# A change to a kernel

A Trainium2 kernel in Tile for eight cores. Each change is traced through the code before it is run; then its result is given, and at the end why.

## The inputs

From the reference program:

~~~python
kernel_name = 'mk_adaln_d1_jaxref_r4_f7cf9a'
~~~

The reference program's inputs, by name, type and shape, before any split over the cores:

~~~text
L0_attn_x: bfloat16 [4, 1024, 512]
L0_attn_ln1_g: bfloat16 [512]
L0_attn_ln1_b: bfloat16 [512]
L0_attn_ln2_g: bfloat16 [512]
L0_attn_ln2_b: bfloat16 [512]
L0_attn_tm_w: bfloat16 [512]
L0_attn_tm_u: bfloat16 [512]
L0_attn_tm_mu_r: bfloat16 [512]
L0_attn_tm_mu_k: bfloat16 [512]
L0_attn_tm_mu_v: bfloat16 [512]
L0_attn_tm_Wr: bfloat16 [512, 512]
L0_attn_tm_Wk: bfloat16 [512, 512]
L0_attn_tm_Wv: bfloat16 [512, 512]
L0_attn_tm_Wout: bfloat16 [512, 512]
L0_attn_cm_mu_r: bfloat16 [512]
L0_attn_cm_mu_k: bfloat16 [512]
L0_attn_cm_Wr: bfloat16 [512, 512]
L0_attn_cm_Wk: bfloat16 [512, 512]
L0_attn_cm_Wv: bfloat16 [512, 512]
L0_ffn_Wr: bfloat16 [8, 512]
L0_ffn_Wg: bfloat16 [8, 352, 512]
L0_ffn_Wu: bfloat16 [8, 352, 512]
L0_ffn_Wd: bfloat16 [8, 512, 352]
L0_ffn_Wsg: bfloat16 [704, 512]
L0_ffn_Wsu: bfloat16 [704, 512]
L0_ffn_Wsd: bfloat16 [512, 704]
L0_c: bfloat16 [4, 512]
L0_wmod: bfloat16 [512, 3072]
~~~

## The kernel

This version passes the check below. Parts that the changes do not touch are left out, as marked.

~~~python
import concourse.bass as bass
import concourse.tile as tile
from concourse import mybir
from concourse.libnrt import PhysicalAddress
from concourse.replica_groups import get_dma_mask_from_physical, logical_to_physical_core_id
BF = mybir.dt.bfloat16
F16 = mybir.dt.float16
F32 = mybir.dt.float32
I32 = mybir.dt.int32
U16 = mybir.dt.uint16
ALU = mybir.AluOpType
ACTF = mybir.ActivationFunctionType
AXX = mybir.AxisListType.X
ET = mybir.EngineType
AX = ("core_a", "core_b", "hbm")
AB = ("core_a", "core_b")
EPS = 1e-5
GROUPS = [list(range(8))]
R = 126
FT = [(0, 128), (128, 128), (256, 96)]
TW = ("tm_Wr", "tm_Wk", "tm_Wv", "tm_Wout", "cm_Wr", "cm_Wk", "cm_Wv")
def input_shard_spec():
    s = {"L0_attn_x": (AB, None, None)}
    for w in TW:
        s["L0_attn_" + w] = (AB, "hbm")
    for w in ("Wg", "Wu", "Wd"):
        s["L0_ffn_" + w] = (AX, None, None)
    s["L0_ffn_Wsg"] = ("hbm", AB)
    s["L0_ffn_Wsu"] = ("hbm", AB)
    s["L0_ffn_Wsd"] = (AB, "hbm")
    return s
def kernel(tc, ins, outs):
    nc = tc.nc
    out = outs[0]
    A = lambda n: ins["L0_attn_" + n]
    Fw = lambda n: ins["L0_ffn_" + n]
    V, S, G, PE, SP = nc.vector, nc.scalar, nc.gpsimd, nc.tensor, nc.sync
    import contextlib
    es = contextlib.ExitStack()
    with es:
        pool = lambda n, b=1: es.enter_context(tc.sbuf_pool(name=n, bufs=b))
        cp, wp, ap_, kp = pool("const"), pool("wts"), pool("act"), pool("work", 2)
        ps = es.enter_context(tc.psum_pool(name="ps", bufs=3))
        pt_cm = tc.psum_pool(name="pt", bufs=1)
        pt = pt_cm.__enter__()
        ep_cm = tc.sbuf_pool(name="early", bufs=1)
        ep = ep_cm.__enter__()
        mm = lambda: ps.tile([128, 512], F32, tag="mm", name="mm")
        ma = lambda: pt.tile([128, 512], F32, tag="ma", name="ma", bufs=2)
        tq = lambda: pt.tile([128, 1024], BF, tag="ma", name="tq", bufs=2)
        mb = lambda: pt.tile([128, 512], F32, tag="mb", name="mb", bufs=1)
        tp = lambda: pt.tile([128, 1024], BF, tag="tp", name="tp", bufs=2)
        man = contextlib.ExitStack()
        man.enter_context(tc.manual_schedule(engines={ET.PE, ET.Activation, ET.DVE, ET.Pool}))
        big = lambda i: ap_.tile([128, 4112], BF, tag=f"big{i}", name=f"big{i}")
        nat1 = ep.tile([128, 1792], BF, tag="nat", name="nat1")[:].rearrange("p (i n) -> p i n", i=7)
# ... lines 57 to 60 left out
        S.dma_start(out=wm[:, :, 512:1024], in_=wmod[:, :, 512:1024])
        S.dma_start(out=wm[:, :, 0:512], in_=wmod[:, :, 0:512])
        vrowA = kp.tile([6, 512], BF, tag="r2", name="vrowA")
        vrowB = kp.tile([12, 512], BF, tag="t2", name="vrowB")
        cown = kp.tile([1, 512], BF, tag="z", name="cown")
        xhr = kp.tile([2, 512], BF, tag="z", name="xhr")
        call = kp.tile([4, 512], BF, tag="t2", name="call")
        pid = nc.sync.partition_id()
        SP.dma_start(out=cown[:], in_=ins["L0_c"][bass.ds(pid // 2, 1), :])
        x_sb = ap_.tile([128, 4, 512], BF, name="x_sb")
# ... lines 71 to 81 left out
        ns = ap_.tile([128, 2052], BF, tag="xa", name="ns")
# ... lines 83 to 88 left out
        wms = ep.tile([128, 4, 256], BF, name="wms")
        SP.dma_start(out=wms[:], in_=wmod[:, :, bass.ds(pid * 256 + 1024, 256)])
        natm = ep.tile([88, 2, 4, 512], BF, name="natm")
        for i, w in enumerate(("Wg", "Wu")):
            SP.dma_start(out=natm[:, i], in_=Fw(w)[0, :, :].rearrange("(a p) n -> p a n", p=88))
        zerob = cp.tile([128, 128], BF, name="zerob")
        G.memset(zerob[:], 0.0)
        ident = cp.tile([128, 128], BF, name="ident")
# ... lines 97 to 102 left out
        mhalf = cp.tile([128, 8], F32, name="mhalf")
        G.memset(mhalf[:], -0.5)
        onesm = cp.tile([128, 128], BF, name="onesm")
        G.memset(onesm[:], 1.0 / 512)
        mtab = cp.tile([128, 8, 5], F32, name="mtab")
# ... lines 108 to 111 left out
        masks = cp.tile([128, 5], F32, name="masks")
# ... lines 113 to 117 left out
        s_bc = ep.tile([128, 512], BF, name="s_bc")
        a_bc = ep.tile([128, 512], BF, name="a_bc")
        onesb = cp.tile([128, 128], BF, name="onesb")
        G.memset(onesb[:], 1.0)
        tri = cp.tile([128, 128], BF, name="tri")
# ... lines 123 to 126 left out
        iota8 = cp.tile([128, 8], F32, name="iota8")
        io(iota8[:], [[1, 8]], base=0, channel_multiplier=0)
        it16 = cp.tile([128, 8, 16], F16, name="it16")
        io(it16[:], [[0, 8], [1, 16]], base=0, channel_multiplier=0)
        it64 = cp.tile([128, 64], F16, name="it64")
        io(it64[:], [[16, 64]], base=0, channel_multiplier=0)
        val4 = cp.tile([128, 2], F32, name="val4")
        io(val4[:], [[512, 2]], base=0, channel_multiplier=4)
        ebase = cp.tile([128, 16], F32, name="ebase")
        G.memset(ebase[:], 2.718281828459045)
        pidx = cp.tile([128, 1], I32, name="pidx")
        io(pidx[:], [[0, 1]], base=0, channel_multiplier=1)
        plo = cp.tile([128, 2], I32, name="plo")
        plof = cp.tile([128, 2], F32, name="plof")
        Qm = cp.tile([128, 128], F16, name="Qm")
        R8 = cp.tile([128, 8], F32, name="R8")
        def consts_v():
            V.tensor_scalar(plo[:, 0:1], pidx[:], 15, None, ALU.bitwise_and)
            V.tensor_scalar(plo[:, 1:2], pidx[:], 4, None, ALU.arith_shift_right)
            V.tensor_copy(plof[:], plo[:])
            V.tensor_scalar(Qm[:], it16[:].rearrange("p a b -> p (a b)"), plof[:, 0:1], None, ALU.is_equal)
            V.tensor_scalar(R8[:], iota8[:], plof[:, 1:2], None, ALU.is_equal)
        src1 = ep.tile([128, 3, 256], BF, name="src1")
        src2 = ep.tile([128, 1024], BF, name="src2")
        src3 = ep.tile([128, 1096], BF, name="src3")
        src4 = wp.tile([128, 2848], BF, name="src4")
        src5 = wp.tile([128, 1536], BF, name="src5")
        dst1 = wp.tile([128, 8, 768], BF, name="dst1")
        dst2 = wp.tile([128, 8, 1024], BF, name="dst2")
        dst3 = wp.tile([128, 8, 1096], BF, name="dst3")
        dst4 = wp.tile([128, 8, 2848], BF, name="dst4")
        dst5 = wp.tile([128, 8, 1536], BF, name="dst5")
        def fill(n, t):
            p = t()
            for _ in range(n):
                PE.matmul(p[:], zerob[:], x_sb[:, 0, :], start=True, stop=True)
        def src_1():
            p = tp()
            for i in range(3):
                for j in range(2):
                    PE.transpose(p[:, (i * 2 + j) * 128:(i * 2 + j + 1) * 128], nat1[:, i, j * 128:(j + 1) * 128], ident[:])
            S.copy(src1[:].rearrange("p a b -> p (a b)"), p[:, 0:768])
        def src_2():
            p = tp()
            for i in range(4):
                for j in range(2):
                    PE.transpose(p[:, (i * 2 + j) * 128:(i * 2 + j + 1) * 128], nat1[:, 3 + i, j * 128:(j + 1) * 128], ident[:])
            S.copy(src2[:], p[:])
            return load_natd()
        def load_natd():
            t = ep.tile([128, 1792], BF, tag="nat", name="natd")[:, 0:1408].rearrange("p (a n) -> p a n", a=4)
            SP.dma_start(out=t, in_=Fw("Wd")[0, :, :].rearrange("(a p) n -> p a n", p=128))
            return t
# ... lines 180 to 192 left out
        def src_3c(p, q, pm):
            S.copy(src3[:, 0:704], p[:, 0:704])
            S.copy(src3[:, 704:960], q[:, 0:256])
            S.copy(src3[0:96, 960:1088], q[0:96, 256:384])
            S.copy(src3[:, 1088:1096], pm[:, 0:8])
        def src_4(i, k2_, eng):
            p = tp()
            for kk in range(2):
                k = k2_ * 2 + kk
                for a in range(4):
                    PE.transpose(p[:, kk * 352 + a * 88:kk * 352 + (a + 1) * 88], natm[:, i, a, k * 128:(k + 1) * 128], ident[0:88, 0:88])
            (S.copy if eng == "S" else V.tensor_copy)(src4[:, i * 1408 + k2_ * 704:i * 1408 + (k2_ + 1) * 704], p[:, 0:704])
        def src_5(f, eng):
            f0, fn = FT[f]
            p = tp()
            for dt in range(4):
                PE.transpose(p[0:fn, dt * 128:(dt + 1) * 128], natd[:, dt, f0:f0 + fn], ident[:])
            (S.copy if eng == "S" else V.tensor_copy)(src5[0:fn, f * 512:(f + 1) * 512], p[0:fn, 0:512])
# ... lines 211 to 213 left out
        warm = cp.tile([128, 1], F32, name="warm")
        S.activation(warm[:], mhalf[:, 0:1], ACTF.Sigmoid)
        src_1()
        ccol = cp.tile([128, 4, 5], F32, name="ccol")
        vcA = cp.tile([128, 4, 6], F32, name="vcA")
        xhc = cp.tile([128, 4, 2], F32, name="xhc")
        vcB = cp.tile([128, 4, 4], F32, name="vcB")
        wrT = cp.tile([128, 4, 8], BF, name="wrT")
        def c_own():
            pv = tp()
            for k in range(4):
                PE.transpose(pv[:, 2 * k:2 * k + 1], cown[:, k * 128:(k + 1) * 128], ident[0:1, 0:1])
            V.tensor_copy(ccol[:, :, 4], pv[:, 0:8:2])
            S.activation(sg[:, :, 4], ccol[:, :, 4], ACTF.Sigmoid)
            V.tensor_mul(sc[:, :, 4], sg[:, :, 4], ccol[:, :, 4])
            V.tensor_copy(scb[:], sc[:, :, 4:5].to_broadcast([128, 4, 128]))
        def c_all():
            pv = tp()
            for k in range(4):
                PE.transpose(pv[:, 4 * k:4 * k + 4], call[:, k * 128:(k + 1) * 128], ident[0:4, 0:4])
            V.tensor_copy(ccol[:, :, 0:4], pv[:, 0:16].rearrange("p (k v) -> p k v", k=4))
            S.activation(sg[:, :, 0:4], ccol[:, :, 0:4], ACTF.Sigmoid)
            V.tensor_mul(sc[:, :, 0:4], sg[:, :, 0:4], ccol[:, :, 0:4])
        def vecs_a():
            pv = tp()
            for k in range(4):
                PE.transpose(pv[:, k * 6:k * 6 + 6], vrowA[:, k * 128:(k + 1) * 128], ident[0:6, 0:6])
            V.tensor_copy(vcA[:], pv[:, 0:24].rearrange("p (k v) -> p k v", k=4))
            V.tensor_scalar(ub[:], vcA[:, :, 5], 18.420680743952367, None, ALU.add)
        def halo_cols():
            pv = tp()
            for k in range(4):
                PE.transpose(pv[:, k * 2:k * 2 + 2], xhr[:, k * 128:(k + 1) * 128], ident[0:2, 0:2])
            V.tensor_copy(xhc[:], pv[:, 0:8].rearrange("p (k v) -> p k v", k=4))
        def vecs_b():
            pv = tp()
            for k in range(4):
                PE.transpose(pv[:, k * 12:k * 12 + 12], vrowB[:, k * 128:(k + 1) * 128], ident[0:12, 0:12])
            V.tensor_copy(vcB[:], pv[:, 0:48].rearrange("p (k v) -> p k v", k=4)[:, :, 0:4])
            V.tensor_copy(wrT[:], pv[:, 0:48].rearrange("p (k v) -> p k v", k=4)[:, :, 4:12])
        def vc(name, k):
            if name in vecA:
                i = vecA.index(name)
                return vcA[:, k, i:i + 1]
            i = vecB.index(name)
            return vcB[:, k, i:i + 1]
        ub = cp.tile([128, 4], F32, name="ub")
        def lhs1(w, ct, dt):
            o = w * 256 + (ct % 2) * 128
            return dst1[:, dt * 2 + ct // 2, o:o + 128]
        def lhs2(w, ct, dt):
            o = w * 256 + (ct % 2) * 128
            return dst2[:, dt * 2 + ct // 2, o:o + 128]
        def row2(w, ct):
            o = w * 256 + (ct % 2) * 128
            return dst2[:, ct // 2:8:2, o:o + 128]
        r4 = lambda p: p[:].rearrange("p (a b) -> p a b", a=4)
        cc_cm = tc.collective(replica_groups=GROUPS, shared_outs=[dst1[:], dst2[:], dst3[:], dst4[:], dst5[:]], sems=10)
        cc1 = cc_cm.__enter__()
        def gather(i, d, s_):
            sap = s_[:].rearrange("p a b -> p (a b)") if len(s_.shape) == 3 else s_[:]
            inc = cc1.remote_dma_broadcast_einops(d[:], sap, remote_sem=cc1.sems[i], repeat="R p f -> S p R f",
                                                  local_sem=cc1.sems[5 + i])
            cc1.wait_inc(cc1.sems[5 + i], G.remote_dma_broadcast_local_sem_inc, acquire_for_writing=[s_[:]])
            cc1.wait_inc(cc1.sems[i], inc, acquire=[d[:]])
        gather(0, dst1, src1)
        sg = cp.tile([128, 4, 5], F32, name="sg")
        sc = cp.tile([128, 4, 5], BF, name="sc")
        scb = cp.tile([128, 4, 128], BF, name="scb")
        def mod_row(src):
            p = mm()
            for k in range(4):
                PE.matmul(p[:], scb[:, k, :], src[:, k, :], start=(k == 0), stop=(k == 3))
            return p
        def mod_cols():
            pv = tp()
            for i, t in enumerate((s_bc, a_bc)):
                for k in range(4):
                    PE.transpose(pv[:, (i * 4 + k) * 2:(i * 4 + k) * 2 + 1], t[0:1, k * 128:(k + 1) * 128], ident[0:1, 0:1])
            V.tensor_copy(mcol[:, 0:8], pv[:, 0:16:2])
        def newstat():
            mv = kp.tile([128, 2, 2], F32, tag="mv", bufs=4, name="mv")
            rs = kp.tile([128, 2], F32, tag="rs", bufs=4, name="rs")
            return mv, rs
        def bn(st_, u, src):
            st = kp.tile([128, 6], F32, tag="st", bufs=6, name="st")
            V.bn_stats(st[:], src)
            V.bn_aggr(st_[0][:, u, :], st[:])
        def powr(dst, src, n):
            G.tensor_scalar(dst, src, EPS, None, ALU.add)
            G.tensor_tensor(dst, dst, mhalf[:, 0:n], ALU.pow)
        def rstd(st_):
            powr(st_[1][:], st_[0][:, :, 1], 2)
        def apply(st_, u, dst, src, eng):
            mv, rs = st_
            if eng == "S":
                nm = kp.tile([128, 1], F32, tag="nm", bufs=4, name="nm")
                V.scalar_tensor_tensor(nm[:], mv[:, u, 0:1], -1.0, rs[:, u:u + 1], ALU.mult, ALU.mult)
                S.activation(dst, src, ACTF.Identity, bias=nm[:], scale=rs[:, u:u + 1])
            else:
                V.tensor_scalar(dst, src, mv[:, u, 0:1], rs[:, u:u + 1], ALU.subtract, ALU.mult)
        class Halo:
            def __init__(self, src, n):
                self.src, self.n = src, n
            def sums(self):
                n = self.n
                e = kp.tile([128, 4, 4], F32, tag="he", name="he")[:, :, 0:2 * n]
                hl = kp.tile([128, 2, 4, 4], BF, tag="hl", name="hl")[:, :, :, 0:2 * n]
                V.tensor_copy(e[:, :, 0:n], self.src)
                V.tensor_mul(e[:, :, n:2 * n], self.src, self.src)
                V.tensor_copy(hl[:, 0], e)
                V.tensor_sub(hl[:, 1], e, hl[:, 0])
                self.hl = hl
            def sums_pe(self):
                n = self.n
                self.p = mm()
                for i in range(2):
                    for k in range(4):
                        PE.matmul(self.p[:, 0:2 * n], onesm[:], self.hl[:, i, k, :], start=(i == 0 and k == 0), stop=(i == 1 and k == 3))
            def stat(self):
                n = self.n
                self.m = kp.tile([128, 4], F32, tag="hm_", name="hm_")
                V.tensor_copy(self.m[:, 0:2 * n], self.p[:, 0:2 * n])
                q = kp.tile([128, 2], F32, tag="hq", name="hq")
                V.tensor_mul(q[:, 0:n], self.m[:, 0:n], self.m[:, 0:n])
                V.tensor_sub(q[:, 0:n], self.m[:, n:2 * n], q[:, 0:n])
                powr(q[:, 0:n], q[:, 0:n], n)
                self.q = q
                z = kp.tile([128, 4, 2], F32, tag="hz", name="hz")
                V.tensor_sub(z[:, :, 0:n], self.src, self.m[:, 0:n].unsqueeze(1).to_broadcast([128, 4, n]))
                self.z = z
            def out(self, dst, sc_, of_):
                n, z = self.n, self.z
                V.tensor_mul(z[:, :, 0:n], z[:, :, 0:n], self.q[:, 0:n].unsqueeze(1).to_broadcast([128, 4, n]))
                V.tensor_mul(z[:, :, 0:n], z[:, :, 0:n], sc_.to_broadcast([128, 4, n]))
                V.tensor_add(dst, z[:, :, 0:n], of_.to_broadcast([128, 4, n]))
        def transposed(pz, z, u):
            for k in range(4):
                PE.transpose(pz[:, k * 256 + u * 128:k * 256 + (u + 1) * 128], z[:, k * 128:(k + 1) * 128], ident[:])
        h_sb = ap_.tile([128, 4, 512], BF, tag="h_sb", name="h_sb")
        hT = ap_.tile([128, 4, 514], BF, tag="hT", name="hT")
        xa = ap_.tile([128, 2052], BF, tag="xa", name="xa")[:, 0:2048].rearrange("p (t d) -> p t d", t=4)
        h2T = ap_.tile([128, 2052], BF, tag="h2T", name="h2T")[:].rearrange("p (k n) -> p k n", k=4)
        hraw = cp.tile([128, 4, 2], F32, name="hraw")
        zt2 = lambda: kp.tile([128, 2, 512], BF, tag="z", name="z", bufs=2)
        zt = cp.tile([128, 4, 2], F32, name="zt")
        xah = cp.tile([128, 4, 1], F32, name="xah")
        zh = cp.tile([128, 4, 1], F32, name="zh")
        hz_ = lambda g: h_sb[:, 2 * g:2 * g + 2, :]
        def evac(dst, pz, sc_, of_):
            for k in range(4):
                S.activation(dst(k), pz[:, k * 256:(k + 1) * 256], ACTF.Identity, bias=of_(k), scale=sc_(k))
        def mixes(dsts, srcT, mus, lo, n, soff, ways):
            dl = kp.tile([128, 4, 258], BF, tag="dl", name="dl")
            cur = [srcT[:, k, lo + soff:lo + soff + n] for k in range(4)]
            prv = [srcT[:, k, lo + soff - 1:lo + soff - 1 + n] for k in range(4)]
            def one(i, k):
                d, mu, way = dsts[i], mus[i], ways[i]
                if i == 0:
                    V.tensor_sub(dl[:, k, 0:n], cur[k], prv[k])
                if way == "G":
                    S.activation(d[:, k, lo:lo + n], dl[:, k, 0:n], ACTF.Identity, scale=vc(mu, k))
                    G.tensor_tensor(d[:, k, lo:lo + n], d[:, k, lo:lo + n], prv[k], ALU.add)
                elif way == "S":
                    S.activation(d[:, k, lo:lo + n], dl[:, k, 0:n], ACTF.Identity, scale=vc(mu, k))
                    V.tensor_add(d[:, k, lo:lo + n], d[:, k, lo:lo + n], prv[k])
                else:
                    V.scalar_tensor_tensor(d[:, k, lo:lo + n], dl[:, k, 0:n], vc(mu, k), prv[k], ALU.mult, ALU.add)
            return [[(lambda i=i, k=k: one(i, k)) for k in range(4)] for i in range(len(dsts))]
        def run(l):
            for f in l:
                f()
        def rkv_pe(g, dt):
            lo, n = (0, 257) if g == 0 else (257, 256)
            pr, pk, pv_ = mm(), mm(), ma() if g == 0 and dt in (1, 2) else mb()
            for w, p, src in ((1, pk, xk), (0, pr, xr), (2, pv_, xv)):
                for ct in range(4):
                    PE.matmul(p[:, 0:n], lhs1(w, ct, dt), src[:, ct, lo:lo + n], start=(ct == 0), stop=(ct == 3))
            return pr, pk, pv_
        def rkv_post(g, dt, ps_):
            lo, n = (0, 257) if g == 0 else (257, 256)
            pr, pk, pv_ = ps_
            ks_ = kp.tile([128, 257], BF, tag="sk", name="sk")
            S.activation(ks_[:, 0:n], pk[:, 0:n], ACTF.Sigmoid, bias=ub[:, dt:dt + 1])
            rs_ = kp.tile([128, 257], BF, tag="sr", name="sr")
            S.activation(rs_[:, 0:n], pr[:, 0:n], ACTF.Sigmoid)
            vs_ = kp.tile([128, 257], BF, tag="sv", name="sv")
            V.tensor_mul(vs_[:, 0:n], pv_[:, 0:n], ks_[:, 0:n])
            V.tensor_mul(rw[:, dt, lo:lo + n], vs_[:, 0:n], rs_[:, 0:n])
        def rkv(g, dt):
            rkv_post(g, dt, rkv_pe(g, dt))
        def wout(g):
            pp = []
            for u in range(2):
                tt = g * 2 + u
                p = ma()
                PE.matmul(p[:], ident[:], h_sb[:, tt, :], start=True, stop=False)
                for ct in range(4):
                    PE.matmul(r4(p), rw[:, ct, 1 + tt * 128:129 + tt * 128], row2(0, ct), start=False, stop=(ct == 3))
                pp.append(p)
            return pp
        def wout_halo():
            p = mm()
            for dt in range(4):
                for ct in range(4):
                    PE.matmul(p[:, dt:dt + 1], lhs2(0, ct, dt), rw[:, ct, 0:1], start=(ct == 0), stop=(ct == 3))
            V.tensor_add(xah[:, :, 0], hraw[:, :, 1], p[:, 0:4])
        ga = cp.tile([128, 512], BF, name="ga")
        gb = cp.tile([128, 512], BF, name="gb")
        def late_a():
            mr = cp.tile([128, 8, 2, 4], F32, name="mr")
            V.tensor_mul(mr[:], dst3[:, :, 1088:1096].rearrange("p r (t b) -> p r t b", t=2),
                         masks[:, 1:5].unsqueeze(1).unsqueeze(1).to_broadcast([128, 8, 2, 4]))
            mv_ = cp.tile([128, 16], F32, name="mvl")
# ... lines 428 to 430 left out
            gs = cp.tile([128, 16], F32, name="gs")
# ... lines 432 to 436 left out
            V.tensor_copy(mcol[:, 16:20], mv_[:, 12:16])
            return mv_
        def late_dg(mv_, o):
            dgs = []
            for k in range(4):
                dg = kp.tile([128, 128], BF, tag="dA", name="dg", bufs=4)
                V.tensor_scalar(dg[:], ident[:], mv_[:, o + k:o + k + 1], None, ALU.mult)
                dgs.append(dg)
            return dgs
        def late_row(dst, dgs):
            p = mm()
            for k in range(4):
                PE.matmul(p[:, k * 128:(k + 1) * 128], onesb[:], dgs[k][:], start=True, stop=True)
            S.copy(dst[:], p[:])
        k2 = ap_.tile([128, 4, 514], BF, tag="hT", name="k2")
        def s2_base(g):
            for tt in (2 * g, 2 * g + 1):
                G.tensor_tensor(xa[:, tt, :], xa[:, tt, :], ga[:], ALU.mult)
                G.tensor_tensor(xa[:, tt, :], xa[:, tt, :], x_sb[:, tt, :], ALU.add)
        def s2_k(g, dt):
            lo = g * 256
            p = mm()
            for ct in range(4):
                PE.matmul(p[:, 0:256], lhs2(2, ct, dt), xk[:, ct, lo:lo + 256], start=(ct == 0), stop=(ct == 3))
            rk = kp.tile([128, 256], BF, tag="rk", name="rk")
            S.activation(rk[:], p[:, 0:256], ACTF.Relu)
            V.tensor_mul(k2[:, dt, lo:lo + 256], rk[:], rk[:])
        def s2_r(tt):
            p = mm()
            for ct in range(4):
                PE.matmul(r4(p), xr[:, ct, tt * 128:(tt + 1) * 128], row2(1, ct), start=(ct == 0), stop=(ct == 3))
            r2 = kp.tile([128, 512], BF, tag="r2", name="r2")
            S.activation(r2[:], p[:], ACTF.Sigmoid)
            V.tensor_mul(r2[:], r2[:], ga[:])
            return r2
        def s2_v(tt, r2):
            p = mm()
            for ct in range(4):
                PE.matmul(r4(p), k2[:, ct, tt * 128:(tt + 1) * 128], row2(3, ct), start=(ct == 0), stop=(ct == 3))
            t = kp.tile([128, 512], BF, tag="t2", name="t2")
            V.tensor_mul(t[:], p[:], r2[:])
            V.tensor_add(x1[:, tt, :], t[:], xa[:, tt, :])
        rt = [dict(), dict()]
        t_ = lambda g, shape, dt_, name: ap_.tile(shape, dt_, name=f"{name}{g}")
        def r_logits(g):
            p = mm()
            for u in range(2):
                for k in range(4):
                    PE.matmul(p[:, u * 8:u * 8 + 8], hms[g][:, u * 128:(u + 1) * 128, k], wrT[:, k, :], start=(k == 0), stop=(k == 3))
            m8 = t_(g, [128, 2, 8], F32, "m8")
            ix = t_(g, [128, 2, 8], mybir.dt.uint32, "ix")
            for u in range(2):
                V.max(m8[:, u, :], p[:, u * 8:u * 8 + 8])
            for u in range(2):
                V.max_index(ix[:, u, :], m8[:, u, :], p[:, u * 8:u * 8 + 8])
            ixf = t_(g, [128, 2, 2], F32, "ixf")
            V.tensor_copy(ixf[:], ix[:, :, 0:2].rearrange("p u c -> p c u"))
            M = t_(g, [128, 2, 2, 8], BF, "M")
            V.tensor_tensor(M[:].rearrange("p c u e -> p (c u) e"), iota8[:].unsqueeze(1).to_broadcast([128, 4, 8]),
                            ixf[:].rearrange("p c u -> p (c u)").unsqueeze(2).to_broadcast([128, 4, 8]), ALU.is_equal)
            Ms = t_(g, [128, 2, 8], BF, "Ms")
            V.tensor_add(Ms[:], M[:, 0], M[:, 1])
            rt[g].update(m8=m8, ixf=ixf, M=M, Ms=Ms)
        def r_slots(g):
            ms = rt[g]["Ms"]
            p = mm()
            PE.matmul(p[:, 0:8], tri[:], ms[:, 0, :], start=True, stop=True)
            PE.matmul(p[:, 8:16], onesb[:], ms[:, 0, :], start=True, stop=False)
            PE.matmul(p[:, 8:16], tri[:], ms[:, 1, :], start=False, stop=True)
            PE.matmul(p[:, 16:24], onesb[:], ms[:, 0, :], start=True, stop=False)
            PE.matmul(p[:, 16:24], onesb[:], ms[:, 1, :], start=False, stop=True)
            sm_ = t_(g, [128, 2, 2, 8], F32, "smk")
            V.tensor_tensor(sm_[:], rt[g]["M"][:], p[:, 0:16].rearrange("p (u e) -> p u e", u=2).unsqueeze(1).to_broadcast([128, 2, 2, 8]), ALU.mult)
            cnt = t_(g, [128, 9], F32, "cnt")
            V.tensor_scalar(cnt[:, 0:8], p[:, 16:24], 1.0, float(R), ALU.max, ALU.min)
            pos = t_(g, [128, 4], F32, "pos")
            V.reduce_sum(pos[:], sm_[:].rearrange("p c u e -> p (c u) e"), axis=AXX)
            V.reduce_max(cnt[:, 8:9], p[:, 16:24], axis=AXX)
            ov = t_(g, [128, 4], F32, "ov")
            V.tensor_scalar(ov[:], pos[:], R - 0.5, 4096.0, ALU.is_ge, ALU.mult)
            sl = t_(g, [128, 4], F32, "sl")
            V.scalar_tensor_tensor(sl[:], rt[g]["ixf"][:].rearrange("p c u -> p (c u)"), 128.0, pos[:], ALU.mult, ALU.add)
            rt[g]["cnt"] = cnt
            if g == 1:
                V.tensor_max(cnt[:], cnt[:], rt[0]["cnt"][:])
            V.tensor_add(sl[:], sl[:], ov[:])
            if g == 1:
                cnti = t_(g, [128, 9], I32, "cnti")
                V.tensor_copy(cnti[:], cnt[:])
                rt[0]["cnti"] = cnti
            si = t_(g, [128, 4], I32, "si")
            V.tensor_copy(si[:], sl[:])
            V.tensor_scalar(si[:], si[:], 15, None, ALU.bitwise_and)
            lo = t_(g, [128, 4], F32, "lo")
            V.tensor_copy(lo[:], si[:])
            hi = t_(g, [128, 4], F32, "hi")
            V.tensor_sub(hi[:], sl[:], lo[:])
            rt[g].update(sl=sl, lo=lo, hi=hi)
        def r_lists(g):
            p = mm()
            for j in range(4):
                a = kp.tile([128, 128], F16, tag="dA", name="dA", bufs=4)
                V.tensor_scalar(a[:], it16[:].rearrange("p a b -> p (a b)"), rt[g]["lo"][:, j:j + 1], None, ALU.is_equal)
                b = kp.tile([128, 64], F16, tag="dB", name="dB", bufs=4)
                V.tensor_scalar(b[:], it64[:], rt[g]["hi"][:, j:j + 1], val4[:, j % 2:j % 2 + 1], ALU.is_equal, ALU.mult)
                PE.matmul(p[:, 0:64], a[:], b[:], start=(j == 0), stop=(j == 3))
            idx = cp.tile([128, 64], U16, name=f"idx{g}")
            V.tensor_copy(idx[:], p[:, 0:64])
            rt[g]["idx"] = idx
        def r_picks(g, p):
            sl = rt[g]["sl"]
            ia = t_(g, [128, 4], F32, "ia")
            V.tensor_scalar(ia[:], sl[:], 511.5, None, ALU.is_lt)
            sb_ = t_(g, [128, 4], F32, "sb")
            V.tensor_scalar(sb_[:], sl[:], 1023.0, -638.0, ALU.min, ALU.add)
            q = t_(g, [128, 2, 4], F32, "pq")
            V.scalar_tensor_tensor(q[:, 0], sl[:], -126.0, ia[:], ALU.add, ALU.mult)
            ib = t_(g, [128, 4], F32, "ib")
            V.tensor_scalar(ib[:], sl[:], 511.5, None, ALU.is_gt)
            V.tensor_mul(q[:, 1], sb_[:], ib[:])
            V.tensor_scalar(q[:], q[:], 126.0, 2.0, ALU.add, ALU.mult)
            rb = t_(g, [128, 8, 8], F16, "rb")
            V.tensor_mul(rb[:], q[:].rearrange("p a b -> p (a b)").unsqueeze(2).to_broadcast([128, 8, 8]), R8[:].unsqueeze(1).to_broadcast([128, 8, 8]))
            PE.matmul(p[:, 0:64], Qm[:], rb[:].rearrange("p a b -> p (a b)"), start=True, stop=True)
            pidx_ = t_(g, [128, 64], U16, "pidx")
            V.tensor_copy(pidx_[:], p[:, 0:64])
            rt[g]["pidx"] = pidx_
        def r_exp(g):
            m8 = rt[g]["m8"]
            d = t_(g, [128, 2, 8], F32, "dd")
            V.tensor_sub(d[:], m8[:], m8[:, :, 0:1].to_broadcast([128, 2, 8]))
            e1 = t_(g, [128, 2, 8], F32, "e1")
            G.tensor_tensor(e1[:].rearrange("p u e -> p (u e)"), ebase[:], d[:].rearrange("p u e -> p (u e)"), ALU.pow)
            rt[g]["e1"] = e1
        def r_weights(g):
            e1 = rt[g]["e1"]
            sm2 = t_(g, [128, 2], F32, "sm2")
            V.reduce_sum(sm2[:], e1[:], axis=AXX)
            V.reciprocal(sm2[:], sm2[:])
            w = t_(g, [128, 2, 2], F32, "w")
            V.tensor_mul(w[:], e1[:, :, 0:2], sm2[:].unsqueeze(2).to_broadcast([128, 2, 2]))
            rt[g]["w"] = w
        def overflow(rr, fp):
            flag = nc.values_load(rr[0]["cnti"][0:1, 8:9], engines=[ET.PE, ET.Activation, ET.DVE], min_val=0, max_val=512,
                                  skip_runtime_bounds_check_because="a count of the 512 tokens of a core")
            with tc.If(flag > R):
                for g in range(2):
                    dense(g, rr[g], fp, (bases, x1)[g])
        def dense(g, r, fp, base):
                hm = hms[g]
                wf = fp.tile([128, 2, 8], F32, tag="wf", name="wf")
                wg = fp.tile([128, 2, 8], F32, tag="wg", name="wg")
                V.tensor_mul(wf[:], r["M"][:, 0], r["w"][:, :, 0:1].to_broadcast([128, 2, 8]))
                V.tensor_mul(wg[:], r["M"][:, 1], r["w"][:, :, 1:2].to_broadcast([128, 2, 8]))
                V.tensor_add(wf[:], wf[:], wg[:])
                acc = [kp.tile([128, 512], F32, tag="dl", name="acc") for u in range(2)]
                for u in range(2):
                    V.memset(acc[u][:], 0.0)
                for e in range(8):
                    gu = fp.tile([128, 3, 256], BF, tag="fgu", name="fgu")
                    for f, (f0, fn) in enumerate(FT):
                        pg, pu = mm(), mm()
                        for k in range(4):
                            PE.matmul(pg[0:fn, 0:256], dst4[:, e, k * 352 + f0:k * 352 + f0 + fn], hm[:, :, k], start=(k == 0), stop=(k == 3))
                        for k in range(4):
                            PE.matmul(pu[0:fn, 0:256], dst4[:, e, 1408 + k * 352 + f0:1408 + k * 352 + f0 + fn], hm[:, :, k], start=(k == 0), stop=(k == 3))
                        sl = fp.tile([128, 256], BF, tag="fsl", name="fsl")
                        S.activation(sl[0:fn, :], pg[0:fn, 0:256], ACTF.Silu)
                        V.tensor_mul(gu[0:fn, f, :], sl[0:fn, :], pu[0:fn, 0:256])
                    for u in range(2):
                        p = mm()
                        for f, (f0, fn) in enumerate(FT):
                            PE.matmul(p[:], gu[0:fn, f, u * 128:(u + 1) * 128], dst5[0:fn, e, f * 512:(f + 1) * 512], start=(f == 0), stop=(f == 2))
                        V.scalar_tensor_tensor(acc[u][:], p[:], wf[:, u, e:e + 1], acc[u][:], ALU.mult, ALU.add)
                for u in range(2):
                    V.tensor_mul(acc[u][:], acc[u][:], gb[:])
                    V.tensor_add(base[:, g * 2 + u, :], base[:, g * 2 + u, :], acc[u][:])
                V.memset(r["w"][:], 0.0)
        def shared(g):
            hm = hms[g]
            gu = w1[:, 4096:5632].rearrange("p (h f n) -> p h f n", h=2, f=3)
            def up_pe(hh, f):
                f0, fn = FT[f]
                pp = mm()
                for j in range(2):
                    for k in range(4):
                        PE.matmul(pp[0:fn, j * 256:(j + 1) * 256], dst3[:, k * 2 + hh, j * 352 + f0:j * 352 + f0 + fn], hm[:, :, k], start=(k == 0), stop=(k == 3))
                return pp
            def up_post(hh, f, pp):
                f0, fn = FT[f]
                sl = late.tile([128, 256], BF, tag="sl", name="sl", bufs=2)
                S.activation(sl[0:fn, :], pp[0:fn, 0:256], ACTF.Silu)
                V.tensor_mul(gu[0:fn, hh, f, :], sl[0:fn, :], pp[0:fn, 256:512])
            def down(u):
                tt = g * 2 + u
                p = mm()
                for hh in range(2):
                    for f, (f0, fn) in enumerate(FT):
                        PE.matmul(r4(p), gu[0:fn, hh, f, u * 128:(u + 1) * 128], dst3[0:fn, hh:8:2, 704 + f * 128:704 + (f + 1) * 128],
                                  start=(hh == 0 and f == 0), stop=(hh == 1 and f == 2))
                t = kp.tile([128, 512], BF, tag="t2", name="t2")
                V.tensor_mul(t[:], p[:], gb[:])
                V.tensor_add(bases[:, tt, :], t[:], x1[:, tt, :])
            hf = [(hh, f) for hh in range(2) for f in range(3)]
            return (lambda i: up_pe(*hf[i])), (lambda i, pp: up_post(*hf[i], pp)), down
        def gather_e(e2):
            hg = late.tile([128, 2, 256, 4], BF, tag="hg", name="hg", bufs=2)
            for g in range(2):
                G.indirect_copy(hg[:, g, 0:255, :], hms[g], rt[g]["idx"][:, e2 * 16:(e2 + 1) * 16], i_know_this_is_slow=True)
            return hg
        def up_e(e, hgp, set_):
            n = nc.values_load(rt[0]["cnti"][0:1, e:e + 1], engines=[ET.PE], min_val=1, max_val=R,
                               skip_runtime_bounds_check_because="clamped to 1..R by max and min")
            r0, r1 = PE.shape_register(2 * e), PE.shape_register(2 * e + 1)
            PE.move_shape([r0, r1], [[(4, n), (1024, 2)], [(1, n), (128, 2)]])
            ba, bb, bc = set_
            o2 = lambda b, i: b[:, i * 256:(i + 1) * 256].rearrange("p (g n) -> p g n", g=2)[:, :, 0:R]
            hg = hgp[:, :, (e % 2) * 128:(e % 2) * 128 + R, :]
            for j in range(2):
                for f, (f0, fn) in enumerate(FT):
                    o = o2((ba, bb)[j], f) if f < 2 else o2(bc, j)
                    for k in range(4):
                        PE.matmul(o.shape_from_register(r1),
                                  dst4[:, e, j * 1408 + k * 352 + f0:j * 1408 + k * 352 + f0 + 128],
                                  hg[:, :, :, k].shape_from_register(r0), start=(k == 0), stop=(k == 3))
            sl = late.tile([128, 768], BF, tag="esl", name="esl", bufs=2)
            gu = late.tile([128, 768], BF, tag="egu", name="egu", bufs=2)
            S.activation(sl[:, 0:512], ba[:], ACTF.Silu)
            S.activation(sl[:, 512:768], bc[:, 0:256], ACTF.Silu)
            V.tensor_mul(gu[:, 0:512], sl[:, 0:512], bb[:])
            V.tensor_mul(gu[:, 512:768], sl[:, 512:768], bc[:, 256:512])
            return gu, r1, o2
        def down_e(e, gu, r1, o2):
            for dt in range(4):
                for f, (f0, fn) in enumerate(FT):
                    PE.matmul(o2(py[dt // 2], dt % 2).shape_from_register(r1),
                              dst5[:, e, f * 512 + dt * 128:f * 512 + (dt + 1) * 128],
                              o2(gu, f).shape_from_register(r1), start=(f == 0), stop=(f == 2))
            for i in range(2):
                V.tensor_scalar(y[:, :, 0, e * 128:e * 128 + R, i], o2(py[0], i), mcol[:, 16 + i:17 + i], None, ALU.mult)
                S.activation(y[:, :, 1, e * 128:e * 128 + R, i], o2(py[1], i), ACTF.Identity, scale=mcol[:, 18 + i:19 + i])
        def picks(g, grp):
            for j in range(2):
                G.indirect_copy(ysel[g][:, grp, j], y[:, g, j, grp * 512:(grp + 1) * 512, :],
                                rt[g]["pidx"][:, grp * 32:(grp + 1) * 32], i_know_this_is_slow=True)
        def combine(tt):
            g, u = tt // 2, tt % 2
            pp = []
            for c in range(2):
                p = mm()
                o = (c * 2 + u) * 128
                for k in range(4):
                    for grp in range(2):
                        PE.matmul(p[:, k * 128:(k + 1) * 128], ysel[g][:, grp, k // 2, o:o + 128, k % 2], ident[:], start=(grp == 0), stop=(grp == 1))
                pp.append(p)
            w = rt[g]["w"]
            t = kp.tile([128, 512], F32, tag="dl", name="cmb")
            V.scalar_tensor_tensor(t[:], pp[0][:], w[:, u, 0:1], bases[:, tt, :], ALU.mult, ALU.add)
            V.scalar_tensor_tensor(outT[tt], pp[1][:], w[:, u, 1:2], t[:], ALU.mult, ALU.add)
        mcol = cp.tile([128, 20], F32, name="mcol")
        xrk = big(0)[:].rearrange("p (a k n) -> p a k n", a=2, k=4)
        xr, xk = xrk[:, 0], xrk[:, 1]
        xsrc = lambda g: [x_sb[:, g * 2 + u, :] for u in range(2)]
        hsrc = lambda g: [h_sb[:, g * 2 + u, :] for u in range(2)]
        c_own()
# ... lines 702 to 707 left out
        pa = mod_row(wm[:, :, 512:1024])
        S.activation(a_bc[:], pa[:], ACTF.Identity, bias=1.0)
        for u in range(2):
            bn(st0[1], u, xsrc(1)[u])
        rstd(st0[1])
        apply(st0[0], 1, hsrc(0)[1], xsrc(0)[1], "S")
        apply(st0[0], 0, hsrc(0)[0], xsrc(0)[0], "V")
        halo_cols()
        H0 = Halo(xhc[:], 2)
# ... lines 717 to 721 left out
        for u in range(2):
            apply(st0[1], u, hsrc(1)[u], xsrc(1)[u], "V")
        H0.stat()
        add_s(0)
# ... lines 726 to 737 left out
        add_s(1)
        z10 = zt2()
        for u in range(2):
            apply(st1[0], u, z10[:, u], hsrc(0)[u], "V")
        H1.stat()
        gather(1, dst2, src2)
        vecs_a()
        s3 = src_3()
        pz0 = tp()
        for u in range(2):
            transposed(pz0, z10[:, u], u)
        for u in range(2):
            bn(st1[1], u, hsrc(1)[u])
        rstd(st1[1])
        g1_ = lambda k: vc("ln1_g", k)
        b1_ = lambda k: vc("ln1_b", k)
        evac(lambda k: hT[:, k, 2:258], pz0, g1_, b1_)
        H1.out(zt[:], vcA[:, :, 0:1], vcA[:, :, 1:2])
        V.tensor_scalar(hT[:, :, 0:2], zt[:], maskc, None, ALU.mult)
# ... lines 757 to 762 left out
        run(m0[0][0:2])
        z11 = zt2()
        for u in range(2):
            apply(st1[1], u, z11[:, u], hsrc(1)[u], "V")
        run(m0[0][2:4])
        pz1 = tp()
        for u in range(2):
            transposed(pz1, z11[:, u], u)
        run(m0[2])
        src_4(0, 0, "S")
        evac(lambda k: hT[:, k, 258:514], pz1, g1_, b1_)
        run(m0[1])
        src_4(0, 1, "S")
# ... lines 776 to 808 left out
        q12 = rkv_pe(1, 2)
        z20 = zt2()
        apply(st2[0], 1, z20[:, 1], pp0[1][:], "S")
        apply(st2[0], 0, z20[:, 0], pp0[0][:], "V")
        rkv_post(1, 2, q12)
        H2.out(zh[:], vcB[:, :, 0:1], vcB[:, :, 1:2])
        V.tensor_scalar(h2T[:, :, 0:1], zh[:], maskc, None, ALU.mult)
        q13 = rkv_pe(1, 3)
        dgb = late_dg(mvl, 12)
        pz0 = tp()
        for u in range(2):
            transposed(pz0, z20[:, u], u)
        late_row(gb, dgb)
        g2_ = lambda k: vc("ln2_g", k)
        b2_ = lambda k: vc("ln2_b", k)
        rkv_post(1, 3, q13)
        evac(lambda k: h2T[:, k, 1:257], pz0, g2_, b2_)
        for u in range(2):
            S.copy(xa[:, u, :], pp0[u][:])
        fill(5, mb)
        pp1 = wout(1)
        N2 = ("cm_mu_k", "cm_mu_r")
        n0 = mixes((xk, xr), h2T, N2, 0, 256, 1, "VG")
        run(n0[0])
        run(n0[1])
        for u in range(2):
            bn(st2[1], u, pp1[u][:])
        rstd(st2[1])
        for dt in range(4):
            s2_k(0, dt)
        s2_base(0)
        z21 = zt2()
        apply(st2[1], 1, z21[:, 1], pp1[1][:], "S")
        apply(st2[1], 0, z21[:, 0], pp1[0][:], "V")
        r20 = [s2_r(tt) for tt in (0, 1)]
        pz1 = tp()
        for u in range(2):
            transposed(pz1, z21[:, u], u)
        fill(6, mb)
        evac(lambda k: h2T[:, k, 257:513], pz1, g2_, b2_)
        for u in range(2):
            S.copy(xa[:, 2 + u, :], pp1[u][:])
        ep_cm.__exit__(None, None, None)
        late = es.enter_context(tc.sbuf_pool(name="late", bufs=1))
        w1 = wp.tile([128, 8, 768], BF, tag="dst1", name="w1")[:].rearrange("p a b -> p (a b)")
        x1 = w1[:, 0:2048].rearrange("p (t d) -> p t d", t=4)
        hms = [w1[:, 2048 + 1024 * g:3072 + 1024 * g].rearrange("p (n k) -> p n k", k=4) for g in range(2)]
        land = nc.dram_tensor("land", [8, 4, 128, 512], BF)
        bases = ap_.tile([128, 4, 512], BF, tag="h_sb", name="bases")
        st3 = [newstat() for g in range(2)]
        n1 = mixes((xk, xr), h2T, N2, 256, 256, 1, "VG")
        run(n1[0])
        for tt in (0, 1):
            s2_v(tt, r20[tt])
        run(n1[1])
        for dt in range(4):
            s2_k(1, dt)
        s2_base(1)
        for u in range(2):
            bn(st3[0], u, x1[:, u, :])
        rstd(st3[0])
        r21 = [s2_r(tt) for tt in (2, 3)]
        z30 = zt2()
        apply(st3[0], 1, z30[:, 1], x1[:, 1, :], "S")
        apply(st3[0], 0, z30[:, 0], x1[:, 0, :], "V")
        c3 = lambda k: mcol[:, 12 + k:13 + k]
        b3 = lambda k: mcol[:, 8 + k:9 + k]
        for tt in (2, 3):
            s2_v(tt, r21[tt - 2])
        pz0 = tp()
        for u in range(2):
            transposed(pz0, z30[:, u], u)
        evac(lambda k: hms[0][:, :, k], pz0, c3, b3)
        for u in range(2):
            bn(st3[1], u, x1[:, 2 + u, :])
        rstd(st3[1])
        upe0, upo0, down0 = shared(0)
        r_logits(0)
        z31 = zt2()
        apply(st3[1], 1, z31[:, 1], x1[:, 3, :], "S")
        apply(st3[1], 0, z31[:, 0], x1[:, 2, :], "V")
        r_slots(0)
        pz1 = tp()
        for u in range(2):
            transposed(pz1, z31[:, u], u)
        r_exp(0)
        sq = [upe0(0), upe0(1)]
        evac(lambda k: hms[1][:, :, k], pz1, c3, b3)
        r_lists(0)
        r_logits(1)
        r_exp(1)
        pt_cm.__exit__(None, None, None)
        pb = es.enter_context(tc.psum_pool(name="pb", bufs=1))
        set0 = [pb.tile([128, 512], F32, name=f"set{i}") for i in range(3)]
        py = [pb.tile([128, 512], F32, name=f"py{i}") for i in range(2)]
        for b in set0 + py:
            PE.matmul(b[:], zerob[:], x_sb[:, 0, :], start=True, stop=True)
        r_slots(1)
        for i in range(2):
            upo0(i, sq[i])
        r_lists(1)
        hgs = [gather_e(0)]
        for i in range(2, 6):
            upo0(i, upe0(i))
        for g in range(2):
            r_weights(g)
        overflow(rt, late)
        outA = ap_.tile([128, 2052], BF, tag="xa", name="outA")
        outT = [outA[:, t * 512:(t + 1) * 512] for t in range(4)]
        y = wp.tile([128, 8, 1024], BF, tag="dst2", name="y")[:].rearrange("p e n -> p (e n)").rearrange("p (g j n i) -> p g j n i", g=2, j=2, i=2)
        ysel = [big(g)[:, 0:4096].rearrange("p (a j n i) -> p a j n i", a=2, j=2, i=2) for g in range(2)]
        sets = [set0, [mm() for i in range(3)]]
        for b in sets[1]:
            PE.matmul(b[:], zerob[:], x_sb[:, 0, :], start=True, stop=True)
        for g in range(2):
            for j in range(2):
                G.memset(y[:, g, j].rearrange("p (e n) i -> p e n i", e=8)[:, :, R:128, :], 0.0)
        of = out[:, :, :].rearrange("b t d -> (b t) d").rearrange("(r t p) d -> r t p d", r=8, t=4)
        prev = None
        for e in range(8):
            if e % 2 == 0 and e < 6:
                hgs.append(gather_e(e // 2 + 1))
            if e == 6:
                picks(0, 0)
                picks(1, 0)
            cur = up_e(e, hgs[e // 2], sets[e % 2])
            if e == 0:
                r_picks(0, py[0])
                r_picks(1, py[1])
            if prev is not None:
                down_e(e - 1, *prev)
            prev = cur
        down_e(7, *prev)
        cc_cm.__exit__(None, None, None)
        with tc.collective(replica_groups=GROUPS, shared_outs=[land[:, :, :, :]], sems=4) as cc:
            def send(g):
                for arm in tc.SwitchCoreId([ET.Pool, ET.SP]):
                    rank = arm.logical % 8
# ... lines 947 to 980 left out
~~~

## The check

Each version is built for the chip and then run in the instruction-level simulator with its race detector on. The run must end, and the outputs must be finite and agree with the reference within bounds. A version can fail by a data race, a semaphore race, a deadlock, NaN or inf, wrong values, a read of memory that it has not written, or a refusal by the build. The simulator fills memory that was never written with NaN and refuses most reads of bytes that still belong to an earlier tile. Tile gives a tile its slot at its first write; tiles of one tag take their slots in the order in which the code first writes them, while other ready work may be reordered; a deadlock over slots is found when the kernel is built.

## Change 1, to the kernel above

~~~diff
--- before.py
+++ after.py
@@ -543,7 +543,7 @@
             idx = cp.tile([128, 64], U16, name=f"idx{g}")
             V.tensor_copy(idx[:], p[:, 0:64])
             rt[g]["idx"] = idx
-        def r_picks(g, p):
+        def r_picks(g):
             sl = rt[g]["sl"]
             ia = t_(g, [128, 4], F32, "ia")
             V.tensor_scalar(ia[:], sl[:], 511.5, None, ALU.is_lt)
@@ -557,10 +557,14 @@
             V.tensor_scalar(q[:], q[:], 126.0, 2.0, ALU.add, ALU.mult)
             rb = t_(g, [128, 8, 8], F16, "rb")
             V.tensor_mul(rb[:], q[:].rearrange("p a b -> p (a b)").unsqueeze(2).to_broadcast([128, 8, 8]), R8[:].unsqueeze(1).to_broadcast([128, 8, 8]))
-            PE.matmul(p[:, 0:64], Qm[:], rb[:].rearrange("p a b -> p (a b)"), start=True, stop=True)
-            pidx_ = t_(g, [128, 64], U16, "pidx")
-            V.tensor_copy(pidx_[:], p[:, 0:64])
-            rt[g]["pidx"] = pidx_
+            rt[g]["rb"] = rb
+        def r_picks_pe(p):
+            for g in range(2):
+                PE.matmul(p[:, g * 64:g * 64 + 64], Qm[:], rt[g]["rb"][:].rearrange("p a b -> p (a b)"), start=True, stop=True)
+            pidx_ = cp.tile([128, 128], U16, name="pidxs")
+            V.tensor_copy(pidx_[:], p[:, 0:128])
+            for g in range(2):
+                rt[g]["pidx"] = pidx_[:, g * 64:g * 64 + 64]
         def r_exp(g):
             m8 = rt[g]["m8"]
             d = t_(g, [128, 2, 8], F32, "dd")
@@ -595,7 +599,7 @@
                 for e in range(8):
                     gu = fp.tile([128, 3, 256], BF, tag="fgu", name="fgu")
                     for f, (f0, fn) in enumerate(FT):
-                        pg, pu = mm(), mm()
+                        pg, pu = set0[0], set0[1]
                         for k in range(4):
                             PE.matmul(pg[0:fn, 0:256], dst4[:, e, k * 352 + f0:k * 352 + f0 + fn], hm[:, :, k], start=(k == 0), stop=(k == 3))
                         for k in range(4):
@@ -604,7 +608,7 @@
                         S.activation(sl[0:fn, :], pg[0:fn, 0:256], ACTF.Silu)
                         V.tensor_mul(gu[0:fn, f, :], sl[0:fn, :], pu[0:fn, 0:256])
                     for u in range(2):
-                        p = mm()
+                        p = set0[2]
                         for f, (f0, fn) in enumerate(FT):
                             PE.matmul(p[:], gu[0:fn, f, u * 128:(u + 1) * 128], dst5[0:fn, e, f * 512:(f + 1) * 512], start=(f == 0), stop=(f == 2))
                         V.scalar_tensor_tensor(acc[u][:], p[:], wf[:, u, e:e + 1], acc[u][:], ALU.mult, ALU.add)
@@ -615,9 +619,9 @@
         def shared(g):
             hm = hms[g]
             gu = w1[:, 4096:5632].rearrange("p (h f n) -> p h f n", h=2, f=3)
-            def up_pe(hh, f):
+            def up_pe(hh, f, t):
                 f0, fn = FT[f]
-                pp = mm()
+                pp = t()
                 for j in range(2):
                     for k in range(4):
                         PE.matmul(pp[0:fn, j * 256:(j + 1) * 256], dst3[:, k * 2 + hh, j * 352 + f0:j * 352 + f0 + fn], hm[:, :, k], start=(k == 0), stop=(k == 3))
@@ -638,7 +642,7 @@
                 V.tensor_mul(t[:], p[:], gb[:])
                 V.tensor_add(bases[:, tt, :], t[:], x1[:, tt, :])
             hf = [(hh, f) for hh in range(2) for f in range(3)]
-            return (lambda i: up_pe(*hf[i])), (lambda i, pp: up_post(*hf[i], pp)), down
+            return (lambda i, t=mm: up_pe(*hf[i], t)), (lambda i, pp: up_post(*hf[i], pp)), down
         def gather_e(e2):
             hg = late.tile([128, 2, 256, 4], BF, tag="hg", name="hg", bufs=2)
             for g in range(2):
@@ -825,7 +829,7 @@
         evac(lambda k: h2T[:, k, 1:257], pz0, g2_, b2_)
         for u in range(2):
             S.copy(xa[:, u, :], pp0[u][:])
-        fill(5, mb)
+        fill(13, mm)
         pp1 = wout(1)
         N2 = ("cm_mu_k", "cm_mu_r")
         n0 = mixes((xk, xr), h2T, N2, 0, 256, 1, "VG")
@@ -868,58 +872,65 @@
             bn(st3[0], u, x1[:, u, :])
         rstd(st3[0])
         r21 = [s2_r(tt) for tt in (2, 3)]
-        z30 = zt2()
-        apply(st3[0], 1, z30[:, 1], x1[:, 1, :], "S")
-        apply(st3[0], 0, z30[:, 0], x1[:, 0, :], "V")
+        S.activation(warm[:], mhalf[:, 0:1], ACTF.Silu)
         c3 = lambda k: mcol[:, 12 + k:13 + k]
         b3 = lambda k: mcol[:, 8 + k:9 + k]
         for tt in (2, 3):
             s2_v(tt, r21[tt - 2])
+        fill(5, mm)
+        z30 = zt2()
+        apply(st3[0], 1, z30[:, 1], x1[:, 1, :], "S")
+        apply(st3[0], 0, z30[:, 0], x1[:, 0, :], "V")
         pz0 = tp()
         for u in range(2):
             transposed(pz0, z30[:, u], u)
-        evac(lambda k: hms[0][:, :, k], pz0, c3, b3)
         for u in range(2):
             bn(st3[1], u, x1[:, 2 + u, :])
         rstd(st3[1])
+        evac(lambda k: hms[0][:, :, k], pz0, c3, b3)
         upe0, upo0, down0 = shared(0)
-        r_logits(0)
+        tpf = lambda: pt.tile([128, 512], F32, tag="tp", name="tpf", bufs=2)
+        fill(7, mm)
         z31 = zt2()
         apply(st3[1], 1, z31[:, 1], x1[:, 3, :], "S")
         apply(st3[1], 0, z31[:, 0], x1[:, 2, :], "V")
-        r_slots(0)
+        r_logits(0)
+        q = [upe0(0, ma)]
         pz1 = tp()
         for u in range(2):
             transposed(pz1, z31[:, u], u)
         r_exp(0)
-        sq = [upe0(0), upe0(1)]
         evac(lambda k: hms[1][:, :, k], pz1, c3, b3)
+        r_slots(0)
+        q += [upe0(1, ma), upe0(2, mb)]
         r_lists(0)
         r_logits(1)
         r_exp(1)
+        q += [upe0(3, tpf)]
+        upo0(0, q[0])
+        r_slots(1)
+        q += [upe0(4, tpf), upe0(5)]
+        upo0(1, q[1])
+        r_lists(1)
+        hgs = [gather_e(0)]
+        for i in range(2, 6):
+            upo0(i, q[i])
         pt_cm.__exit__(None, None, None)
         pb = es.enter_context(tc.psum_pool(name="pb", bufs=1))
         set0 = [pb.tile([128, 512], F32, name=f"set{i}") for i in range(3)]
         py = [pb.tile([128, 512], F32, name=f"py{i}") for i in range(2)]
-        for b in set0 + py:
+        sets = [set0, [mm() for i in range(3)]]
+        for b in sets[0] + py + sets[1]:
             PE.matmul(b[:], zerob[:], x_sb[:, 0, :], start=True, stop=True)
-        r_slots(1)
-        for i in range(2):
-            upo0(i, sq[i])
-        r_lists(1)
-        hgs = [gather_e(0)]
-        for i in range(2, 6):
-            upo0(i, upe0(i))
         for g in range(2):
             r_weights(g)
         overflow(rt, late)
+        for g in range(2):
+            r_picks(g)
         outA = ap_.tile([128, 2052], BF, tag="xa", name="outA")
         outT = [outA[:, t * 512:(t + 1) * 512] for t in range(4)]
         y = wp.tile([128, 8, 1024], BF, tag="dst2", name="y")[:].rearrange("p e n -> p (e n)").rearrange("p (g j n i) -> p g j n i", g=2, j=2, i=2)
         ysel = [big(g)[:, 0:4096].rearrange("p (a j n i) -> p a j n i", a=2, j=2, i=2) for g in range(2)]
-        sets = [set0, [mm() for i in range(3)]]
-        for b in sets[1]:
-            PE.matmul(b[:], zerob[:], x_sb[:, 0, :], start=True, stop=True)
         for g in range(2):
             for j in range(2):
                 G.memset(y[:, g, j].rearrange("p (e n) i -> p e n i", e=8)[:, :, R:128, :], 0.0)
@@ -932,9 +943,8 @@
                 picks(0, 0)
                 picks(1, 0)
             cur = up_e(e, hgs[e // 2], sets[e % 2])
-            if e == 0:
-                r_picks(0, py[0])
-                r_picks(1, py[1])
+            if e == 1:
+                r_picks_pe(py[0])
             if prev is not None:
                 down_e(e - 1, *prev)
             prev = cur
~~~

### Trace

1. Hunks in order.
   - `r_picks(g)` loses its matmul and ends at `rb`. The new `r_picks_pe(p)` writes `p[:, 0:128]` in two halves and makes one `cp` tile `pidxs` of [128,128] U16.
   - `dense` takes `set0[0]`, `set0[1]`, `set0[2]` (pool `pb`) instead of `mm()`.
   - `shared` takes a tile maker `t`, default `mm`.
   - `fill(5, mb)` becomes `fill(13, mm)`.
   - In the stage-3 section `z30` moves after `s2_v`, a Silu on `warm` is added, `fill(5, mm)` and `fill(7, mm)` are added, and `evac` of `hms[0]` moves after `bn`. The six `upe0` results go to ma, ma, mb, tp, tp, mm.
   - `r_slots(1)`, `r_lists(1)`, `gather_e(0)` and all `upo0` move before the exit of `pt`. `sets[1]` is taken and zeroed before `overflow`, and `r_picks` runs after it.
   - In the expert loop the pick matmuls move from e=0 to e=1.

2. Does `r_picks_pe` find its operands? `rb` is stored under `rt[g]["rb"]` by `r_picks(g)`, which runs for both g before the loop. `Qm` comes from `consts_v`, whose call is left out, but the matmul already used it. g=0 writes columns 0:64 and g=1 writes 64:128 of `py[0]`. Both are `start=True, stop=True`, so the bits cleared by the second start harm nothing: no later matmul accumulates onto the first half. The copy reads 0:128, all written, from PSUM on VectorE, into U16 in SBUF. Legal.

3. Is `py[0]` free at e=1? At e=0, `prev is None`, so no `down_e` runs. At e=1 the order is `up_e(1)`, `r_picks_pe(py[0])`, `down_e(0)`. `down_e(0)` starts its groups on `py[0]` only after the copy's read, an ordering Tile tracks. The first use of `pidx` is `picks(0, 0)` at e=6. The slice `pidx_[:, g*64:g*64+64]` then `[:, grp*32:(grp+1)*32]` stays inside 64 columns: g=1, grp=1 gives 96:128. Closed.

4. What do the columns of `py[0]` beyond n hold when `down_e(0)` evacuates `0:R`? Pick indices, finite numbers, or zeros from the zeroing matmul. Those y entries belong to slots that no token owns. A pick outside its group goes to (0+126)*2 = 252, that is slot 126, which the `G.memset` of `R:128` zeroes. Nothing non-finite enters `combine`.

5. Slots of `ma` (2). Before the change to stage 3 the holders are the two `pp1` tiles, last read by `S.copy(xa[:, 2 + u, :], pp1[u][:])`, which precedes `upe0(0, ma)`. `upe0(0)` and `upe0(1)` take one each. `mb` (1): the last printed writer is `fill(6, mb)`, never read, released after its matmuls; `upe0(2, mb)` follows. `tp` (2): `pz0` is read by `evac(hms[0])`, `pz1` by `evac(hms[1])`. Both are issued before `upe0(3, tpf)` and `upe0(4, tpf)`. Size of `tpf`: 512*4 = 2048 bytes, equal to 1024*2. No growth.

6. Slots of `mm` (3). In order: `fill(7)`, `r_logits(0)`, `r_slots(0)`, `r_lists(0)`, `r_logits(1)`, `r_slots(1)`, `upe0(5)`, `r_lists(1)`, then three for `sets[1]`. The only long holder is `upe0(5)`, read by `upo0(5, q[5])`, which comes before `sets[1]` is first written. `r_lists(1)` needs a slot while `upe0(5)` is held, and the `r_slots(1)` and `r_logits(1)` tiles are past their last reads. Could this deadlock under the manual order? Each slot wait points to an instruction earlier in the code on PE, ACT or DVE, and each of those depends only on still earlier ones. No cycle forms.

7. Does anything take `mm` while `sets[1]` occupies all three? Between the zeroing and the loop there are `r_weights`, `overflow`, `r_picks`, memsets. `dense` was the only user and now takes `set0`. In the loop `up_e`, `down_e`, `picks`, `r_picks_pe` call no `mm()`. `combine` and `shared(1)` callers are in the left-out tail, after the sets' last use as before.

8. PSUM banks: `ps` 3 + `pt` 2+1+2 = 8; after the exit `pb` 3+2 = 5, with 3 again 8. The new `pb` tiles land on banks holding q[0] to q[4]. Their readers, `S.activation(... pp[0:fn, 0:256])` and `V.tensor_mul(... pp[0:fn, 256:512])`, are all issued before `pt_cm.__exit__`, so the release they feed comes before the zeroing matmuls in the code. Ordered through tile release.

9. Unwritten PSUM rows: for f=2, fn=96, `up_pe` writes rows 0:96 and both halves of the columns; `up_post` reads the same rows. `up_e` reads `ba[:]` whole, and every bank in `sets[0] + py + sets[1]` is zeroed over 128 rows and 512 columns first.

10. If `dense` runs, it leaves its own results in `set0`. `up_e` then reads leftover columns beyond n. These are finite, as are expert 0's leftovers when expert 2 reuses the set, and `down_e` feeds only n columns. `V.memset(r["w"][:], 0.0)` also drops the sparse result. In `dense` itself one bank per role only serialises: the read of `pg` comes before the next f's write, tracked by Tile. `set0` is bound before `overflow` is called, so the closure resolves.
    A side question: `dense(0)` adds into `bases`, while no printed `down0` call precedes `overflow`. The order of those two is not altered by the diff; the branch depends on counts above 126, and the tail is left out.

11. Moved reads. `z30` reads `x1[:, 0:2]`, written by `s2_v(0)` and `s2_v(1)`, and `rstd(st3[0])`: both earlier. Tag z keeps the order z21, z30, z31 with two slots, and z21's transposes precede z31. `bn(st3[1])` reads `x1[:, 2:4]` after `s2_v(2)`, `s2_v(3)`. `r_logits(0)` and `upe0(0)` read `hms[0]` after its `evac`. `r_slots(1)` follows `r_logits(1)` and `r_slots(0)`, so `rt[0]["cnt"]` exists. `gather_e(0)` follows `r_lists(1)`, so both `idx` tiles and both `hms` exist.

12. The Silu on `warm` reads `mhalf` (memset early) and writes a tile nobody reads; ACT legal. A table change costs time only: the Trainium skill's ScalarE page says the compiler places a load before each activation that needs one. `fill` writes an `mm` tile with `start` and `stop` from `zerob` and `x_sb`; both still live, since the later zeroing and `s2_base(1)` read `x_sb`. At `fill(13, mm)` the `pr`, `pk` of `q13` are past `rkv_post(1, 3)`.

13. SBUF: two [128,64] U16 tiles in `ap_` go and one [128,128] U16 appears in `cp`; growth is negligible. Name `pidxs` differs from the existing `pidx`. The local `q` list collides with no closure, since `r_picks`, `src_3c` and `stat` have their own.

14. Weighing. No place gave a failure. The riskiest access is the six shared-expert banks spread over the pools just before `pt` closes, with `pb` reusing five of them. It is closed by `for i in range(2, 6): upo0(i, q[i])` standing ahead of `pt_cm.__exit__`. Second is taking `sets[1]` before `overflow`, closed by `pg, pu = set0[0], set0[1]`. The remaining doubt is the left-out tail. The forecast is a pass.

Verdict before the run: it passes the check (chance of passing: 88 in 100).

### Result

The version passed the check.

## Why change 1 passed

A near version deadlocked:

~~~text
concourse.bass_interp.DeadlockException: Deadlock detected!
Tile hg_2488 (needed by I-2489, InstIndirectCopy from kernel.py::649) is waiting for a slot of tag 'hg' (without tag= or offset=, a tile's tag is its name) of pool 'late' (bufs=2); all of that tag's slots are held by hg_1466, hg_2377.
Tile mm_1527 (needed by I-1516, BassTileConditionalBlock from kernel.py::586) is waiting for a slot of tag 'mm' (without tag= or offset=, a tile's tag is its name) of pool 'ps' (bufs=3); all of that tag's slots are held by mm_1490, mm_1491, mm_1492.
If the tiles on a line above must be live at the same time, raise bufs= for their tag or give some of them another tag.
[cut]
~~~

From that version to this one:

~~~diff
--- before.py
+++ after.py
@@ -600,5 +600,5 @@
                     gu = fp.tile([128, 3, 256], BF, tag="fgu", name="fgu")
                     for f, (f0, fn) in enumerate(FT):
-                        pg, pu = mm(), mm()
+                        pg, pu = set0[0], set0[1]
                         for k in range(4):
                             PE.matmul(pg[0:fn, 0:256], dst4[:, e, k * 352 + f0:k * 352 + f0 + fn], hm[:, :, k], start=(k == 0), stop=(k == 3))
@@ -609,5 +609,5 @@
                         V.tensor_mul(gu[0:fn, f, :], sl[0:fn, :], pu[0:fn, 0:256])
                     for u in range(2):
-                        p = mm()
+                        p = set0[2]
                         for f, (f0, fn) in enumerate(FT):
                             PE.matmul(p[:], gu[0:fn, f, u * 128:(u + 1) * 128], dst5[0:fn, e, f * 512:(f + 1) * 512], start=(f == 0), stop=(f == 2))
~~~

The easiest place to break was the move of `sets = [set0, [mm() for i in range(3)]]` ahead of `overflow(rt, late)`. Tag `mm` of pool `ps` has `bufs=3`. The zeroing loop over `sets[0] + py + sets[1]` gives all three slots to `sets[1]`, and they stay held until the odd experts' `up_e` calls have used them, which come after the overflow block.

The near version still had `pg, pu = mm(), mm()` and `p = mm()` in `dense`. Its message names the pair: mm_1527, needed by I-1516, the conditional block, waits on slots held by mm_1490, mm_1491 and mm_1492. Those are the three `sets[1]` tiles, the only `mm` tiles that the printed code writes before the block and reads after it. Their last readers are written behind the block, and the manual order keeps them there, so the slots cannot come free first. The hg_2488 line is likely a consequence: the experts that read the older `hg` tiles also stand behind the block.

Here `pg, pu = set0[0], set0[1]` and `p = set0[2]` ask for no new slot. `set0` is live and zeroed by then, and `up_e(0)` takes it over only after the block. The deciding rule comes from the message: a tile waits while its tag's slots are all held. In the kernel before the change, `sets[1]` was taken only after `overflow`, which protected the `mm()` calls.

On a chip. No chip run of this version is shown, and a pass in the simulator leaves that open.

The trace in hindsight. The forecast was right. Step 7 decided it: nothing may take `mm` while `sets[1]` holds all three slots, and `dense` "now takes `set0`". Step 14 ranked this place second, behind the reuse of the `pt` banks. Recounted, 3 + 5 banks make 8 both before and after the exit of `pt`, and the six shared results do land on ma, ma, mb, tp, tp, mm. The result settles the slot doubts of steps 5 to 8. Step 7's words on `combine` and `shared(1)` rested on the left-out tail. Step 10's doubt, that no printed `down0` call precedes `dense(0)` adding into `bases`, stays open for a run that takes the overflow branch.

To carry over. When a change takes every slot of a tag earlier, list each later request for that tag up to the holders' last read, including requests inside conditional blocks and helper functions written far above.
